# A change to a kernel

A Trainium2 kernel in raw Bass. Each change is traced through the code before it is run; then its result is given, and at the end why.

## The inputs

From the reference program:

~~~python
kernel_name = 'mk_vit_tower_cls_d1_tok_img4096_r4_869221'
~~~

The reference program's inputs, by name, type and shape:

~~~text
x: float32 [32, 128, 64, 2]
cls_tok: float32 [1, 1, 1024]
L0_tok_log_dt: float32 [128]
L0_tok_B: float32 [128, 64, 2]
L0_tok_inv_A_real: float32 [128, 64]
L0_tok_A_imag: float32 [128, 64]
L0_attn_Wq: float32 [1024, 1024]
L0_attn_Wk: float32 [256, 1024]
L0_attn_Wv: float32 [256, 1024]
L0_attn_Wo: float32 [1024, 1024]
L0_ffn_w: float32 [1024, 1024]
L0_ffn_b: float32 [1024]
~~~

## The kernel

This version passes the check below. Parts that the changes do not touch are left out, as marked.

~~~python
from contextlib import ExitStack
from dataclasses import dataclass
import math
from typing import Any
import numpy as np
import concourse.bass as bass
from concourse import mybir
F32 = mybir.dt.float32
F32R = mybir.dt.float32r
BF16 = mybir.dt.bfloat16
I32 = mybir.dt.int32
ALU = mybir.AluOpType
ACT = mybir.ActivationFunctionType
AX = mybir.AxisListType
P = 128
NB = 32
NH = 128
NS = 64
L = 1024
JB = 8
PB = L // JB
HEADS, HKV, DH = 32, 8, 32
GQ = HEADS // HKV
HALVES = HEADS // 16
EC = L // P
KV = HKV * DH
QKV = L + 2 * KV
NBLK = QKV // 512
# ... lines 29 to 34 left out
NCP = NH // CP
# ... lines 36 to 71 left out
def shifted(tile, k):
    m, p = tile
    q = p + k
    return m + q // 2, q % 2
def number(tile):
    return 2 * tile[0] + tile[1]
def nth(tile):
    return number(tile) + 1
def fixed(tile):
    return isinstance(tile[0], int)
def at(tile, n):
    return fixed(tile) and number(tile) == n
def exists(tile, count):
    return not fixed(tile) or 0 <= number(tile) < count
def has_rows(tile):
    return not fixed(tile) or -1 <= number(tile) < NB
def last_rows(tile):
    return at(tile, -1)
def at_least(eng, sem, value):
    if isinstance(value, int) and value <= 0:
        return
    eng.wait_ge(sem, value)
def columns(shape, dtype):
    return int(np.prod(shape)) * mybir.dt.size(dtype) // 4
ARENA = 52016
W_BLOCK = 2 * EC * BK
MIX = (
# ... lines 99 to 111 left out
MIX_LOOP = (("yb", 8192, (2, CP, PB), F32), ("ho", 44096, (2, CH, 2 * PB), F32), ("cls_sb", 48192, (L,), F32))
WEIGHTS = tuple((f"w_{part}{b}", W_BLOCK * b + EC * BK * i, (EC, BK), F32R)
                for b in range(NBLK) for i, part in enumerate(("hi", "lo")))
RAW = (("raw2", 31808, (4, L), F32), ("raw1", 35904, (4, L), F32), ("raw0", 40000, (4, L), F32))
W_PREP = (("w_raw", 36928, (4, L), F32), ("wq", 50496, (2, L), BF16))
ATTENTION = (
    ("xT_hi", 24576, (2, EC, P + 2), F32R), ("xT_lo", 26656, (2, EC, P + 2), F32R),
    ("hbuf", 28736, (2, L), F32), ("xn", 30784, (L,), F32), ("sm", 31808, (2, GQ, P), F32),
    ("qT", 32832, (HALVES, GQ, P), F32), ("kT", 33856, (2, HALVES, P), F32), ("v_sb", 34368, (2, KV), F32),
# ... lines 121 to 127 stand in the diff
    ("ya", 6144, (2, L), F32), ("wo_hi", 8192, (EC, L), F32R), ("wo_lo", 16384, (EC, L), F32R),
    ("cT_hi", 24576, (2, EC, P), F32R), ("cT_lo", 26624, (2, EC, P), F32R), ("ctx_in", 28736, (2, L), F32),
    ("h_in0", 30784, (L,), F32), ("bias_sb", 32832, (L,), F32),
# ... lines 131 to 135 left out
def overlaid(nc, ctx, *layouts):
    tensors = {}
    for i, layout in enumerate(layouts):
        with ExitStack() as placed:
            end = 0
            for name, first, shape, dtype in layout:
                assert first >= end and first % 8 == 0, name
                if first > end:
                    placed.enter_context(nc.sbuf_tensor(f"gap{i}_{end}", [P, first - end], F32))
# ... lines 145 to 147 left out
    ctx.enter_context(nc.sbuf_tensor("arena", [P, ARENA], F32))
    return tensors
def overlaid_banks(nc, ctx, *layouts):
# ... lines 151 to 155 left out
    ctx.enter_context(nc.psum_tensor("banks", [P, 8, BK], F32))
# ... lines 157 to 177 left out
def mix_stage(nc, ctx, x, log_dt, B, inv_A, A_im, consts, h_dram, sbuf, psum, cst, ident_b, half_c, less_magic,
# ... lines 179 to 181 left out
    def sem(name):
        return ctx.enter_context(nc.semaphore("mix_" + name))
# ... lines 184 to 194 left out
    ps = [psum[f"mix_ps{i}"] for i in range(OUT_BANKS)]
    g_ps = psum["mix_g"]
    ident = cst[:, C_ID:C_ID + P]
# ... lines 198 to 209 left out
    turned = sem("turned")
# ... lines 211 to 226 left out
    def sync(sp, load_cls, load_last_rows):
        sp.dma_start(o["x"][:, 0:NS], inv_A).then_inc(in_loaded, 16)
        sp.dma_start(o["x"][:, NS:NS + 1], log_dt.rearrange("(h a) -> h a", a=1)).then_inc(in_loaded, 16)
        sp.dma_start(aim[:], A_im).then_inc(in_loaded, 16)
        sp.dma_start(cst[:], consts[:, 0:C_KEEP]).then_inc(cst_loaded, 16)
        sp.dma_start(cst_mix[:], consts[:, C_KEEP:C_ALL]).then_inc(cst_loaded, 16)
        for r in range(XR):
            sp.dma_start(xin[:, 4 * r:4 * r + 4], x[4 * r:4 * r + 4].rearrange("c h n r -> h c n r")
                         ).then_inc(x_loaded[r], 16)
        sp.dma_start(bin_[:], B).then_inc(b_loaded, 16)
        load_next(sp)
        for k in range(NCP):
            for half in range(2):
                if (k, half) == (0, 1):
                    sp.wait_ge(products, 1)
                    load_cls(sp)
                sp.wait_ge(rows_out, unit(k, half, PAIRS))
                if (k, half) == (NCP - 1, 1):
                    load_last_rows(sp, ho[:, half, CH - 1, :], range(0, 2))
                for j in range(JB // 2):
                    h0 = k * CP + half * CH
                    sp.dma_start(h_dram[0:NB, h0:h0 + CH, 2 * j * PB:2 * (j + 1) * PB],
                                 ho[NB * j:NB * j + NB, half, :, :]).then_inc(rows_stored[half], 16)
# ... lines 250 to 278 left out
        for r, (kind, i) in enumerate(TURNS):
# ... lines 280 to 387 left out
    def vector(v):
# ... lines 389 to 393 left out
        V = nc.vector
# ... lines 395 to 498 left out
        for k in range(1, NCP):
            coefficients(k, 0)
            powers(k)
            if k + 1 < NCP:
# ... lines 503 to 511 stand in the diff
    TAIL = (-1, 1)
    def sem(name):
        return ctx.enter_context(nc.semaphore("att_" + name))
# ... lines 515 to 517 left out
    ident = cst[:, C_ID:C_ID + P]
    cls_sb, w_raw, wq, wq8 = sbuf["cls_sb"], sbuf["w_raw"], sbuf["wq"], sbuf["wq8"]
    xT_hi, xT_lo, hbuf, xn, sm = sbuf["xT_hi"], sbuf["xT_lo"], sbuf["hbuf"], sbuf["xn"], sbuf["sm"]
# ... lines 521 to 530 stand in the diff
    h_end_in = sem("h_end_in")
    v0_out = shared["v0_out"]
# ... lines 533 to 537 left out
    turned = sem("turned")
    hi_done = sem("hi_done")
    lo_done = sem("lo_done")
    ROUNDS = [("w", i) for i in range(EC)] + [("x", i) for i in range(XROUNDS)] + \
             [("w", i) for i in range(EC, NBLK * EC)]
    R_MIX, R_ALL = EC, len(ROUNDS)
# ... lines 544 to 549 left out
    quantised = sem("quantised")
    w_turned = sem("w_turned")
    w_stored = sem("w_stored")
    scales_out = shared["scales_out"]
# ... lines 554 to 556 left out
    rstd_ready = sem("rstd_ready")
    xn_ready = sem("xn_ready")
    x_turned = sem("x_turned")
    x_hi = sem("x_hi")
    x_lo = sem("x_lo")
    projected = sem("projected")
    v_stored = shared["v_stored"]
    rot_ready = sem("rot_ready")
    rope_ready = shared["rope_ready"]
# ... lines 566 to 568 left out
    q_stored = sem("q_stored")
    scored = sem("scored")
    masked = shared["masked"]
    negmax_ready = sem("negmax_ready")
    exp_done = sem("exp_done")
# ... lines 574 to 582 stand in the diff
    rest_out = shared["rest_out"]
    def group_at(t, s, lag):
        return (shifted(t, -1), s - lag) if s >= lag else (shifted(t, -2), s - lag + STEPS)
    def rounds_at(t, s):
        if at(t, -2):
            return {0: range(8, 12), 2: range(12, 14), 5: range(14, 16), 7: range(16, 18)}.get(s, ())
        if at(t, -1) and s < 4:
# ... lines 590 to 596 stand in the diff
        if at(t, -1):
            return {5: 0}.get(s)
# ... lines 599 to 612 left out
        return ()
    def wo_rounds_at(t, s):
# ... lines 615 to 621 stand in the diff
        body((0, 0))
        body((0, 1))
# ... lines 624 to 632 left out
    def load_cls(sp):
        sp.dma_start(cls_sb[:], cls.rearrange("a b e -> (a b) e").to_broadcast([P, L])).then_inc(cls_in, 16)
    def load_last_rows(eng, rows, parts):
        eng.wait_ge(rows_out, 8 * NCP)
# ... lines 637 to 648 stand in the diff
                         .rearrange("a t e -> (a t) e"), ctxo[:, half, :]).then_inc(ctx_stored[half], 16)
        def store_ml(b):
            sp.wait_ge(exp_done, STEPS * number(b) + STEPS)
            sp.dma_start(ml_dram[bass.ds(number(b), 1)], ml[P - 1:P, b[1]].rearrange("p s h -> p (s h)")
                         ).then_inc(ml_stored[b[1]], 16)
        def load_w_pair(i):
            if i < 2:
                sp.wait_ge(turned, R_RAW1)
# ... lines 657 to 665 stand in the diff
                sp.dma_start(h_dram[NB, NB:P], cls.rearrange("a b e -> (a b) e").to_broadcast([P - NB, L])
                             ).then_inc(rest_out, 16)
                sp.dma_start(h_dram[NB, 0:NB], h_dram[0:NB, P - 1, :]).then_inc(rest_out, 16)
# ... lines 669 to 690 stand in the diff
            sp.wait_ge(h_stored[half], 16 * JB // 2 * NCP)
        iterations(sp, body)
    def gpsimd(pool):
        G = nc.gpsimd
# ... lines 695 to 697 left out
        def rope_sum(t, blk):
            cols = KV if blk == 0 else BK
            rows = slice(0, NB if last_rows(t) else P)
# ... lines 701 to 703 left out
            elif blk == 0:
                at_least(pool, k_turned, number(t))
                dst = rsk[:]
            else:
# ... lines 708 to 713 stand in the diff
            G.tensor_tensor(pr[:, g % 4], pr[:, g % 4], ri[:, g % 2, :].unsqueeze(2).to_broadcast([P, GQ, P]),
                            ALU.mult).then_inc(p_ready, 1)
        def save_ctx(b, half):
            pool.wait_ge(ctx_ready, 2 * number(b) + half + 1)
            G.tensor_copy(c_end[:, GQ * half:GQ * half + GQ, bass.ds(number(b), 1)],
                          ctxo[:, half, :].rearrange("p (q k) -> p q k", q=GQ)[:, :, P - 1:P]
                          ).then_inc(ctx_saved, 1)
        def body(t):
# ... lines 722 to 729 stand in the diff
                if s == 1 and has_rows(b):
# ... lines 731 to 744 stand in the diff
    def pe_round(pe, r):
        kind, i = ROUNDS[r]
        if r == 0:
            pe.wait_ge(products, 2 * NCP)
# ... lines 749 to 757 left out
        bank = ps[r % 4 + (4 if r < R_MIX else 0)]
# ... lines 759 to 763 left out
    def tensor(pe, turn_wo, project_first):
        PARTS = ((xT_hi, w_hi), (xT_hi, w_lo), (xT_lo, w_hi))
        def project(t, n0, n1):
            for n in range(n0, n1):
# ... lines 768 to 785 left out
                mm = nc.tensor.matmul(bank[:], x_part[:, t[1], e, tok:tok + P], w_part[blk][:, e, :],
                                      start=(r == 0), stop=(r == EC * 3 - 1))
                if r == EC * 3 - 1:
                    mm.then_inc(projected, 1)
        def turn_k(t):
# ... lines 791 to 797 stand in the diff
            mm.then_inc(k_turned, 1)
# ... lines 799 to 805 stand in the diff
                    pe.wait_ge(x_lo, 2 * nth(b) + 4)
            else:
                pe.wait_ge(q_stored, 2 * u + 1)
            for q in range(GQ):
                mm = nc.tensor.transpose(Y_BANK[:, q * P:(q + 1) * P], rsq[:, q * P:(q + 1) * P], ident)
            mm.then_inc(q_turned, 1)
# ... lines 812 to 818 stand in the diff
                                         xn[:, (4 * r + q) * P:(4 * r + q + 1) * P], ident)
            mm.then_inc(x_turned, 1)
        def turn_w(u):
            pe.wait_ge(quantised, u + 1)
# ... lines 823 to 831 left out
            for i in range(EC):
                mm = nc.tensor.transpose(bank[:, i * P:(i + 1) * P], wq[:, u % 2, i * P:(i + 1) * P], ident_b[:])
            mm.then_inc(w_turned, 1)
        def scores(b, half):
            at_least(pe, masked, STEPS * number(b) + 4 * half)
            pe.wait_ge(q_stored, 2 * number(b) + half + 1)
            pe.wait_ge(k_stored, number(b) + 1)
            if at(b, 0) and half == 0:
                pe.wait_ge(w_stored, 6)
            for q in range(GQ):
                for j in range(4):
                    rows = slice(DH * j, DH * (j + 1))
# ... lines 844 to 900 stand in the diff
                    turn_w(u)
                if has_rows(t):
# ... lines 903 to 911 left out
    def act_round(act, r):
        kind, i = ROUNDS[r]
# ... lines 914 to 916 left out
        bank = ps[r % 4 + (4 if r < R_MIX else 0)]
        if kind == "x":
            nc.scalar.copy(xT_hi[:, :, 4 * i:4 * i + 4, 0],
                           bank[:].rearrange("p (c k) -> p c k", c=4)[:, :, 0].unsqueeze(1)
# ... lines 921 to 927 stand in the diff
                           ).then_inc(k_stored, 1)
        def store_q(t, half):
            act.wait_ge(q_turned, 2 * number(t) + half + 1)
            nc.scalar.copy(qT[:, half], Y_BANK[:].rearrange("p (q k) -> p q k", q=GQ)).then_inc(q_stored, 1)
# ... lines 932 to 939 left out
            a.then_inc(exp_done, 1)
        def split_x(n, r):
# ... lines 942 to 959 stand in the diff
            nc.scalar.activation(wq[:, u % 2, :], w_raw[:, u % 4, :], ACT.Identity, bias=less_magic[:]
                                 ).then_inc(quantised, 1)
# ... lines 962 to 965 left out
        def body(t):
            b, c, n = shifted(t, -1), shifted(t, -2), shifted(t, 1)
            for s in range(STEPS):
# ... lines 969 to 994 stand in the diff
                    store_w(u)
                for u in w_quantise_at(t, s):
# ... lines 997 to 1001 left out
    def vector(v, lower_wo, split_first):
        V = nc.vector
        def lower_round(r):
            kind, i = ROUNDS[r]
# ... lines 1006 to 1015 left out
        def statistics(n):
# ... lines 1017 to 1021 left out
            rows = slice(0, NB if last_rows(n) else P)
            for q in range(2):
                V.bn_stats(st[rows, q, :], hbuf[rows, n[1], q * BK:(q + 1) * BK]).then_inc(stats, 1)
            v.wait_ge(stats, 2 * u + 2)
            V.memset(gate[:], 0.0)
# ... lines 1027 to 1039 stand in the diff
            v.wait_ge(x_hi, 2 * nth(n) + r + 1)
            V.tensor_tensor(xT_lo[:, n[1], 4 * r:4 * r + 4, 1:WHOLE],
# ... lines 1042 to 1044 left out
        def rotate(t, blk):
# ... lines 1046 to 1048 left out
            rows = slice(0, P)
            if last_rows(t):
                cos, sin = (C_EK, C_EK + DH) if blk == 0 else (C_EQ, C_EQ + DH)
                rows = slice(0, NB)
            count = rows.stop
            bank = PROJ[(t[1] + blk) % 2][rows, 0:heads * DH].rearrange("p (h d) -> p h d", d=DH)
# ... lines 1055 to 1061 left out
            V.tensor_tensor(b[:, :, 0:hd], bank[:, :, hd:DH],
                            cst[rows, sin:sin + hd].unsqueeze(1).to_broadcast([count, heads, hd]), ALU.mult)
# ... lines 1064 to 1078 stand in the diff
            at_least(v, exp_done, n - 1)
            V.tensor_tensor(sm[:, g % 2], S_BANK[g % 4][:].rearrange("p (q k) -> p q k", q=GQ),
                            cst[:, C_MASK:C_MASK + P].unsqueeze(1).to_broadcast([P, GQ, P]),
# ... lines 1082 to 1107 left out
        def body(t):
            b, n = shifted(t, -1), shifted(t, 1)
            for s in range(STEPS):
# ... lines 1111 to 1116 stand in the diff
                if exists(d, NB):
                    mask(d, g)
# ... lines 1119 to 1122 left out
                    lower_round(r)
                if s == 1 and has_rows(n):
# ... lines 1125 to 1134 stand in the diff
                if i is not None:
                    round_w(i)
# ... lines 1137 to 1168 left out
def ffn_stage(nc, ctx, bias, h_dram, ctx_dram, tail_dram, v0_dram, scale_dram, ml_dram, out, sbuf, psum, cst, ident_b, half_c,
# ... lines 1170 to 1173 left out
    def sem(name):
        return ctx.enter_context(nc.semaphore("ffn_" + name))
    wo_raw, wo_hi, wo_lo, wq8 = sbuf["wo_raw"], sbuf["wo_hi"], sbuf["wo_lo"], sbuf["wq8"]
    w_scale, bias_sb, ctx_in = sbuf["w_scale"], sbuf["bias_sb"], sbuf["ctx_in"]
    h_in = [sbuf["h_in0"], sbuf["h_in1"]]
    cT_hi, cT_lo, h1, hb, xn, xr = sbuf["cT_hi"], sbuf["cT_lo"], sbuf["h1"], sbuf["hb"], sbuf["f_xn"], sbuf["xr"]
    ya, yo, xq, xqT = sbuf["ya"], sbuf["yo"], sbuf["xq"], sbuf["xqT"]
    prod, ctx_end, c_end = sbuf["prod"], sbuf["ctx_end"], sbuf["c_end"]
    q_end, k_end, v_end = sbuf["q_end"], sbuf["k_end"], sbuf["v_end"]
    ml_end, s_end, nm_end, e_end, w_end = sbuf["ml_end"], sbuf["s_end"], sbuf["nm_end"], sbuf["e_end"], sbuf["w_end"]
    st, mv, ve, rstd, gate, xm, xs, xi = small_sb
    ident = cst[:, C_ID:C_ID + P]
    C_BANK = [psum["ffn_c0"], psum["ffn_c1"]]
    Y_BANK = [psum["ffn_y0"], psum["ffn_y1"]]
    O_BANK = [psum["ffn_o0"], psum["ffn_o1"]]
# ... lines 1189 to 1195 left out
    h_loaded = [sem(f"h_loaded{i}") for i in range(2)]
# ... lines 1197 to 1205 left out
    rstd_ready = sem("rstd_ready")
# ... lines 1207 to 1219 left out
    c_end_turned = sem("c_end_turned")
    end_link = sem("end_link")
# ... lines 1222 to 1228 stand in the diff
    def last_rows(t):
        return at(t, NB)
# ... lines 1231 to 1244 left out
    def load_ctx(sp, n):
        if not fixed(n) or number(n) >= 2:
            sp.wait_ge(c_lo, 2 * number(n) - 2)
        if not last_rows(n):
            for half in range(2):
                sp.wait_ge(ctx_stored[half], 16 * (number(n) + 1))
        src = tail_dram if last_rows(n) else ctx_dram[bass.ds(number(n), 1)].rearrange("a t e -> (a t) e")
        sp.dma_start(ctx_in[:, n[1], :], src).then_inc(ctx_loaded[n[1]], 16)
    def load_h(sp, n):
        if not fixed(n) or number(n) >= 2:
            sp.wait_ge(resid, 2 * number(n) - 2)
        sp.dma_start(h_in[n[1]][:], h_dram[bass.ds(number(n), 1)].rearrange("a t e -> (a t) e")
                     ).then_inc(h_loaded[n[1]], 16)
# ... lines 1258 to 1266 stand in the diff
        sp.dma_start(w_scale[:], scale_dram.to_broadcast([P, L])).then_inc(scales_in, 16)
        sp.wait_ge(scored, 2 * NB)
        sp.dma_start(bias_sb[:], bias.rearrange("(a o) -> a o", a=1).to_broadcast([P, L])).then_inc(bias_in, 16)
    def sync(sp):
        def store(c):
            sp.wait_ge(out_ready, number(c) + 1)
            if last_rows(c):
                for p in range(2):
                    sp.wait_ge(out_stored[p], 16 * NB // 2)
                sp.dma_start(out[:, P, :], yo[0:NB, c[1], :]).then_inc(out_stored[c[1]], 16)
                sp.dma_start(out[:, 0, :], yo[NB:2 * NB, c[1], :]).then_inc(out_stored[c[1]], 16)
            else:
                sp.dma_start(out[bass.ds(number(c), 1), 1:P + 1, :].rearrange("a t e -> (a t) e"),
                             yo[:, c[1], :]).then_inc(out_stored[c[1]], 16)
        def body(t):
            if exists(shifted(t, 2), NT):
                load_ctx(sp, shifted(t, 2))
            if exists(shifted(t, 1), NT) and not at(t, 0):
                load_h(sp, shifted(t, 1))
            if exists(shifted(t, -2), NT):
                store(shifted(t, -2))
            if at(t, 2):
                sp.wait_ge(v0_out, 16)
                for q in range(GQ):
                    sp.dma_start(tail_dram[NB:P].rearrange("t (g q d) -> t g q d", g=HKV, q=GQ)[:, :, q, :],
                                 v0_dram.rearrange("o (g d) -> o g d", g=HKV).to_broadcast([P - NB, HKV, DH])
                                 ).then_inc(rest_out, 16)
            if at(t, 3):
# ... lines 1295 to 1300 stand in the diff
        iterations(sp, body)
        for p in range(2):
            sp.wait_ge(out_stored[p], 16 * ((NT + 1 - p) // 2 + (p == NB % 2)))
# ... lines 1304 to 1384 left out
    def tensor(pe):
# ... lines 1386 to 1412 left out
        def body(t):
# ... lines 1414 to 1425 left out
            if exists(c, NT):
                dense_layer(c, 0)
# ... lines 1428 to 1434 stand in the diff
        def body(t):
            c, n = shifted(t, -1), shifted(t, 1)
            if exists(n, NT) and not last_rows(n):
                upper_ctx(act, n)
            if exists(c, NT):
                act.wait_ge(xq_turned, number(c) + 1)
                nc.scalar.copy(xqT[:, c[1], :, :].rearrange("p c k -> p (c k)"), psb[:]).then_inc(xq_stored, 1)
            if last_rows(n):
                upper_ctx(act, n)
            if at(t, 1):
                act.wait_ge(end_args, 1)
                nc.scalar.activation(e_end[0:NB], w_end[0:NB], ACT.Exp).then_inc(end_exp, 1)
        iterations(act, body)
    def vector(v):
        V = nc.vector
# ... lines 1450 to 1561 left out
    return Engines(sync, gpsimd, tensor, scalar, vector), load_first, load_scales, turn_wo, project_first, copy_wo, lower_wo, \
        upper_first, lower_first
# ... lines 1564 to 1569 stand in the diff
    scale_dram = nc.dram_tensor("w_scales", (1, L), F32, kind="Internal").ap()
    with ExitStack() as ctx:
        sbuf = overlaid(nc, ctx, MIX, MIX_LOOP, WEIGHTS, RAW, W_PREP, ATTENTION, WO_RAW, FFN)
        psum = overlaid_banks(
# ... lines 1574 to 1578 left out
        def sb(name, shape, dt=F32):
            return ctx.enter_context(nc.sbuf_tensor(name, [P] + list(shape), dt))
        def sem(name):
            return ctx.enter_context(nc.semaphore(name))
        cst = sb("cst", (C_KEEP,))
        ident_b = sb("ident_b", (P,), BF16)
        half_c = sb("half_c", (1,))
        less_magic = sb("less_magic", (1,))
        att_small = (sb("ml", (2, 2, HEADS)), sb("ri", (2, GQ)), sb("st", (2, 6)), sb("mv", (2,)), sb("ve", (1,)),
                     sb("rstd", (1,)), sb("gate", (1,)), sb("wmax", (EC,)), sb("wsc", (EC,)), sb("winv", (EC,)))
        ffn_small = (sb("ffn_st", (2, 6)), sb("ffn_mv", (2,)), sb("ffn_ve", (1,)), sb("ffn_rstd", (1,)),
                     sb("ffn_gate", (1,)), sb("xm", (1,)), sb("xs", (2, 1)), sb("xi", (1,)))
        raw_in = [sem(f"raw_in{i}") for i in range(NBLK)]
        wo_in = [sem(f"wo_in{i}") for i in range(2)]
        h_stored = [sem(f"h_stored{i}") for i in range(2)]
# ... lines 1594 to 1602 stand in the diff
            sp.dma_start(raw0[:, 0:2, :], Wk.rearrange("(t p) e -> p t e", p=P)).then_inc(raw_in[0], 16)
            sp.dma_start(raw0[:, 2:4, :], Wv.rearrange("(t p) e -> p t e", p=P)).then_inc(raw_in[0], 16)
# ... lines 1605 to 1609 left out
        def load_wo(sp):
            for b in range(2):
                sp.dma_start(sbuf["wo_raw"][:, 4 * b:4 * b + 4, :],
                             Wo[b * BK:(b + 1) * BK, :].rearrange("(t p) f -> p t f", p=P)).then_inc(wo_in[b], 16)
        def load_w(sp, rows, i):
            return sp.dma_start(rows, w[2 * i * P:2 * (i + 1) * P, :].rearrange("(t p) i -> p t i", p=P))
# ... lines 1616 to 1623 stand in the diff
        with nc.Block() as block:
# ... lines 1625 to 1631 stand in the diff
                mix.gpsimd(pool)
                att.gpsimd(pool)
                ffn.gpsimd(pool)
            @block.tensor
            def _(pe):
                mix.tensor(pe, lambda i: turn_first(pe, i))
                att.tensor(pe, turn_wo, project_first)
                ffn.tensor(pe)
# ... lines 1640 to 1646 stand in the diff
                mix.vector(v)
                att.vector(v, lower_wo, lower_first)
# ... lines 1649 to 1665 left out
~~~

## The check

Each version is built for the chip and then run in the instruction-level simulator with its race detector on. The run must end, and the outputs must be finite and agree with the reference within bounds. A version can fail by a data race, a semaphore race, a deadlock, NaN or inf, wrong values, a read of memory that it has not written, or a refusal by the build. The simulator fills memory that was never written with NaN and refuses most reads of bytes that still belong to an earlier tile. The race detector takes semaphore waits and drains, with what follows from them, as order. Queue order serves between TensorE's matmuls and transposes, except in the row-tile case below; on another engine it does not order a compute instruction's write after an earlier compute instruction's read, whatever the distance. It also counts as data races, when nothing orders them, two engines on one PSUM bank and 32-partition quadrant, reads included; two matmuls from different row tiles of one tiling mode into one bank and quadrant; and two Pool instructions in which different Q7 cores both read or both write the same 16 partitions, the cores being counted from each operand's start partition. A wait on an engine's compute instruction covers its earlier compute instructions. Most reads of SBUF or PSUM bytes last written under another tensor's name are refused, padding included.

## Change 1, to the kernel above

~~~diff
--- before.py
+++ after.py
@@ -121,7 +121,8 @@
     ("pr", 34880, (4, GQ, P), F32), ("pT", 36928, (HALVES, 4, GQ * P), F32), ("ctxo", 41024, (HALVES, GQ * P), F32),
     ("ra", 42048, (BK,), F32), ("rb", 42560, (BK,), F32), ("rsq", 43072, (BK,), F32), ("rsk", 43584, (KV,), F32),
     ("c_end", 43840, (EC, P), F32), ("q_end", 44864, (L,), F32), ("k_end", 45888, (KV,), F32),
-    ("v_end", 46144, (KV,), F32), ("wq8", 46400, (EC, L), BF16))
+    ("v_end", 46144, (KV,), F32), ("wq8", 46400, (EC, L), BF16),
+    ("pB", 50496, (2, 4, GQ, DH), F32), ("v_new", 51520, (KV,), F32))
 WO_RAW = (("wo_raw", 0, (EC, L), F32),)
 FFN = (
     ("h1", 0, (2, L), F32), ("hb", 2048, (2, L), F32), ("f_xn", 4096, (L,), F32), ("xr", 5120, (L,), F32),
@@ -503,9 +504,8 @@
                 whole(k + 1)
             coefficients(k, 1)
     return Engines(sync, gpsimd, tensor, scalar, vector)
-def attention_stage(nc, ctx, cls, h_dram, ctx_dram, tail_dram, ml_dram, v0_dram, scale_dram, sbuf, psum, small_sb, cst,
-                    ident_b, half_c, less_magic, h_stored, products, rows_out, powers_ready, raw_in, load_wo,
-                    load_w, shared):
+def attention_stage(nc, ctx, cls, h_dram, p_dram, ctx_dram, tail_dram, ml_dram, v0_dram, scale_dram, sbuf, psum, small_sb, cst,
+                    ident_b, half_c, less_magic, h_stored, products, rows_out, powers_ready, raw_in, load_w, shared):
     XROUNDS = EC * P // BK
     STEPS = HKV
     WHOLE = P + 1
@@ -521,10 +521,11 @@
     qT, kT, v_sb, pr, pT, ctxo = sbuf["qT"], sbuf["kT"], sbuf["v_sb"], sbuf["pr"], sbuf["pT"], sbuf["ctxo"]
     ra, rb, rsq, rsk, c_end = sbuf["ra"], sbuf["rb"], sbuf["rsq"], sbuf["rsk"], sbuf["c_end"]
     q_end, k_end, v_end = sbuf["q_end"], sbuf["k_end"], sbuf["v_end"]
+    pB, v_new = sbuf["pB"], sbuf["v_new"]
     ml, ri, st, mv, ve, rstd, gate, wmax, wsc, winv = small_sb
     ps = [psum[f"att_ps{i}"] for i in range(8)]
     S_BANK = ps[0:4]
-    PT_BANK = ps[4]
+    C_BANK = ps[4]
     Y_BANK = ps[5]
     PROJ = [ps[6], ps[7]]
     h_loaded = [sem(f"h_loaded{i}") for i in range(2)]
@@ -574,9 +575,13 @@
     inverse_ready = sem("inverse_ready")
     p_ready = sem("p_ready")
     p_turned = shared["p_turned"]
-    p_stored = shared["p_stored"]
+    p_parted = shared["p_parted"]
+    p_whole = [sem(f"p_whole{i}") for i in range(HALVES)]
+    no_keys = sem("no_keys")
+    c_end_zero = sem("c_end_zero")
+    v_moved = sem("v_moved")
     weighed = shared["weighed"]
-    ctx_ready = sem("ctx_ready")
+    ctx_ready = shared["ctx_ready"]
     ctx_saved = shared["ctx_saved"]
     ctx_stored = shared["ctx_stored"]
     ml_stored = shared["ml_stored"]
@@ -590,7 +595,7 @@
             return range(18 + 2 * s, 20 + 2 * s)
         return ()
     def x_bank(n, r):
-        return PT_BANK if r == 1 and fixed(n) and nth(n) <= 2 else Y_BANK
+        return C_BANK if r == 1 and fixed(n) and nth(n) <= 2 else Y_BANK
     def heads_of(g):
         return slice(16 * (g // 4) + g % 4, 16 * (g // 4) + 16, 4)
     def w_round_at(t, s):
@@ -615,7 +620,7 @@
         n = STEPS if at(t, NB + 1) else 0
         return (2 * (s + n) - 2, 2 * (s + n) - 1) if at(t, NB) and s > 0 or at(t, NB + 1) and s == 0 else None
     def w_bank(u):
-        return S_BANK[u % 4] if u < 6 else PT_BANK
+        return S_BANK[u % 4] if u < 6 else C_BANK
     def iterations(eng, body):
         body((-1, 0))
         body((-1, 1))
@@ -637,12 +642,12 @@
         for j in parts:
             cols = L // GQ
             eng.dma_start(hbuf[0:NB, 1, j * cols:(j + 1) * cols], rows[NB * j:NB * j + NB]).then_inc(h_end_in, 16)
-    def sync(sp, load_first, load_scales):
-        def load(t):
-            if not at(t, 0):
-                sp.wait_ge(xn_ready, nth(t) - 1)
-            sp.dma_start(hbuf[:, t[1], :], h_dram[bass.ds(number(t), 1)].rearrange("a t e -> (a t) e")
-                         ).then_inc(h_loaded[t[1]], 16)
+    def load(eng, t):
+        if not at(t, 0):
+            eng.wait_ge(xn_ready, nth(t) - 1)
+        eng.dma_start(hbuf[:, t[1], :], h_dram[bass.ds(number(t), 1)].rearrange("a t e -> (a t) e")
+                      ).then_inc(h_loaded[t[1]], 16)
+    def sync(sp, load_scales):
         def store(b, half):
             sp.wait_ge(ctx_ready, 2 * number(b) + half + 1)
             sp.dma_start(ctx_dram[bass.ds(number(b), 1), :, half * BK:(half + 1) * BK]
@@ -657,9 +662,29 @@
             else:
                 sp.wait_ge(quantised, 2 * i - 2)
             load_w(sp, w_raw[:, 2 * (i % 2):2 * (i % 2) + 2, :], i).then_inc(w_in[i % 2], 16)
+        def no_later_keys():
+            sp.wait_ge(c_end_zero, 1)
+            for k, q in ((2, 0), (3, 0), (3, 1)):
+                sp.dma_start(p_dram[:, DH * k:DH * (k + 1), q, :].rearrange("g k f -> k g f"),
+                             c_end[DH * k:DH * (k + 1)]).then_inc(no_keys, 16)
+        def part_p(b, g):
+            sp.wait_ge(p_turned, STEPS * number(b) + g + 1)
+            for q in range(4):
+                keys = min(q + 2, 4)
+                sp.dma_start(p_dram[g].rearrange("(k d) q f -> q d k f", k=4)[q, :, 0:keys],
+                             pB[DH * q:DH * (q + 1), g % 2, 0:keys].rearrange("d k h f -> d k (h f)")
+                             ).then_inc(p_parted[g % 2], 16)
+        def whole_p(b, g):
+            if at(b, 0) and g == 0:
+                sp.wait_ge(quantised, EC)
+                sp.wait_ge(no_keys, 48)
+            sp.wait_ge(p_parted[g % 2], 256 * number(b) + 64 * (g // 2) + 64)
+            sp.dma_start(pT[:, g // 4, g % 4, :], p_dram[g].rearrange("k q f -> k (q f)")
+                         ).then_inc(p_whole[g // 4], 16)
         def body(t):
-            if exists(shifted(t, 2), NB):
-                load(shifted(t, 2))
+            c = shifted(t, -2)
+            if exists(shifted(t, 2), NB) and fixed(t) and number(t) <= 0:
+                load(sp, shifted(t, 2))
             if at(t, -2):
                 load_w_pair(0)
                 load_w_pair(1)
@@ -669,22 +694,27 @@
             if at(t, 0):
                 load_w_pair(2)
                 load_w_pair(3)
+                no_later_keys()
             if at(t, 1):
-                sp.wait_ge(v_stored, nth((0, 0)) + 1)
+                sp.wait_ge(v_moved, 1)
                 sp.dma_start(v0_dram, v_sb[0:1, 0, :]).then_inc(v0_out, 16)
             if at(t, 2):
                 sp.wait_ge(w_scaled, EC // 2)
                 with nc.allow_non_contiguous_dma(reason="1024 scales"):
                     sp.dma_start(scale_dram.rearrange("a (t p) -> (a p) t", p=P), wsc[:]).then_inc(scales_out, 16)
-            if at(t, NB - 1):
-                sp.wait_ge(projected, NBLK * nth(t) + 1)
-                load_wo(sp)
-            if at(t, NB):
-                load_first(sp)
-            if exists(shifted(t, -2), NB):
-                store_ml(shifted(t, -2))
-                store(shifted(t, -2), 0)
-                store(shifted(t, -2), 1)
+            for s in range(STEPS):
+                if s == 4 and exists(c, NB):
+                    store(c, 0)
+                d, g = group_at(t, s, 4)
+                if exists(d, NB):
+                    part_p(d, g)
+                d, g = group_at(t, s, 5)
+                if exists(d, NB):
+                    whole_p(d, g)
+                if s == 1 and exists(c, NB):
+                    store_ml(c)
+                if s == 7 and exists(c, NB):
+                    store(c, 1)
             if at(t, NB):
                 load_scales(sp)
         for half in range(2):
@@ -708,6 +738,11 @@
                 at_least(pool, q_turned, 2 * number(t) + blk - 1)
                 dst = rsq[:]
             G.tensor_tensor(dst, ra[rows, 0:cols], rb[rows, 0:cols], ALU.add).then_inc(rope_ready, 1)
+        def normalise(n):
+            G.tensor_scalar(xn[:], hbuf[:, n[1], :], mv[:, 0:1], rstd[:], ALU.subtract, ALU.mult
+                            ).then_inc(xn_ready, 1)
+        def move_v(t):
+            G.tensor_copy(v_sb[:, t[1], :], v_new[:]).then_inc(v_moved, 1)
         def normalise_p(b, g):
             n = STEPS * number(b) + g
             pool.wait_ge(inverse_ready, n + 1)
@@ -722,8 +757,16 @@
             b, c, n = shifted(t, -1), shifted(t, -2), shifted(t, 1)
             if at(t, -1):
                 pool.wait_ge(xn_ready, 1)
-                G.memset(c_end[:], 0.0)
+                G.memset(c_end[:], 0.0).then_inc(c_end_zero, 1)
             for s in range(STEPS):
+                if s == 2 and exists(b, NB):
+                    pool.wait_ge(v_stored, nth(b) + 1)
+                    if not fixed(b) or number(b) >= 2:
+                        pool.wait_ge(weighed, 2 * (number(b) - 1))
+                        pool.wait_ge(v0_out, 16)
+                if s == 3 and has_rows(n) and not last_rows(n):
+                    pool.wait_ge(rstd_ready, nth(n) + 1)
+                    pool.wait_ge(x_turned, 2 * nth(n))
                 d, g = group_at(t, s, 3)
                 if exists(d, NB):
                     normalise_p(d, g)
@@ -731,14 +774,18 @@
                     rope_sum(b, 2)
                 if s == 2 and has_rows(n):
                     inverse_deviation(n)
-                if s == 3 and exists(c, NB):
-                    save_ctx(c, 0)
+                if s == 2 and exists(b, NB):
+                    move_v(b)
+                if s == 3 and has_rows(n) and not last_rows(n):
+                    normalise(n)
                 if s == 4 and has_rows(t):
                     rope_sum(t, 0)
-                if s == 5 and exists(c, NB):
-                    save_ctx(c, 1)
+                if s == 4 and exists(c, NB):
+                    save_ctx(c, 0)
                 if s == 7 and has_rows(t):
                     rope_sum(t, 1)
+                if s == 7 and exists(c, NB):
+                    save_ctx(c, 1)
         pool.wait_ge(cls_var_ready, 1)
         G.tensor_tensor(rstd[:], ve[:], half_c[:], ALU.pow).then_inc(cls_rstd_ready, 1)
         iterations(pool, body)
@@ -791,7 +838,6 @@
             u = number(t)
             pe.wait_ge(rope_ready, NBLK * nth(t) + 1)
             at_least(pe, q_stored, 2 * u)
-            at_least(pe, ctx_ready, 2 * u - 2)
             pe.wait_ge(x_lo, 2 * nth(t) + 2)
             for a in range(HALVES):
                 mm = nc.tensor.transpose(Y_BANK[:, a * P:(a + 1) * P], rsk[:, a * P:(a + 1) * P], ident)
@@ -799,7 +845,6 @@
         def turn_q(b, half):
             u = number(b)
             pe.wait_ge(rope_ready, NBLK * nth(b) + 2 + half)
-            at_least(pe, ctx_ready, 2 * u - 2 + half)
             if half == 0:
                 pe.wait_ge(k_stored, u + 1)
                 if exists(shifted(b, 1), NB):
@@ -812,7 +857,6 @@
         def turn_x(n, r):
             pe.wait_ge(xn_ready, nth(n) + 1)
             at_least(pe, x_lo, 2 * nth(n) + (r if x_bank(n, r) is Y_BANK else 0))
-            at_least(pe, ctx_ready, 2 * number(n) - 4)
             at_least(pe, k_stored, number(n))
             for q in range(4):
                 mm = nc.tensor.transpose(x_bank(n, r)[:, q * P:(q + 1) * P],
@@ -844,57 +888,44 @@
                     mm = nc.tensor.matmul(S_BANK[j][:, q * P:(q + 1) * P], qT[rows, half, q, :],
                                           kT[rows, b[1], half, :], start=True, stop=True)
             mm.then_inc(scored, 1)
-        def turn_p(b, g):
-            n = STEPS * number(b) + g
-            pe.wait_ge(p_ready, n + 1)
-            at_least(pe, p_stored, n)
-            if at(b, 0) and g == 0:
-                pe.wait_ge(w_stored, EC)
-            for q in range(GQ):
-                mm = nc.tensor.transpose(PT_BANK[:, q * P:(q + 1) * P], pr[:, g % 4, q, :], ident)
-            mm.then_inc(p_turned, 1)
         def weigh(b, half):
             u = number(b)
-            pe.wait_ge(p_stored, STEPS * u + 4 * half + 4)
-            pe.wait_ge(v_stored, nth(b) + 1)
+            if at(b, 0) and half == 0:
+                pe.wait_ge(w_stored, EC)
+            pe.wait_ge(p_whole[half], 64 * (u + 1))
+            pe.wait_ge(v_moved, u + 1)
             at_least(pe, ctx_ready, 2 * u + half)
-            if exists(shifted(b, 1), NB):
-                pe.wait_ge(q_stored, 2 * u + 3 + half)
-            else:
-                pe.wait_ge(q_stored, 2 * u + 2)
             for j in range(4):
                 g = 4 * half + j
                 for q in range(GQ):
-                    mm = nc.tensor.matmul(Y_BANK[DH * q:DH * (q + 1), j * P:(j + 1) * P],
+                    mm = nc.tensor.matmul(C_BANK[DH * q:DH * (q + 1), j * P:(j + 1) * P],
                                           v_sb[:, b[1], g * DH:(g + 1) * DH],
-                                          pT[:, half, j, q * P:(q + 1) * P], start=True, stop=True)
+                                          pT[:, half, j, :].rearrange("p (a h f) -> p h a f", a=4, h=GQ)[:, q],
+                                          start=True, stop=True)
             mm.then_inc(weighed, 1)
         def body(t):
             b, c, n = shifted(t, -1), shifted(t, -2), shifted(t, 1)
             per_step = NBLK * EC * 3 // STEPS
             ahead = 4
             for s in range(STEPS):
+                if s % 4 == 1 and exists(b, NB):
+                    scores(b, s // 4)
+                if s == 5 and exists(t, NB):
+                    turn_k(t)
                 if has_rows(t):
                     project(t, s * per_step, s * per_step + ahead)
-                if s % 4 == 1 and exists(b, NB):
-                    scores(b, s // 4)
-                d, g = group_at(t, s, 4)
-                if exists(d, NB):
-                    turn_p(d, g)
                 if s == 0 and exists(b, NB):
                     turn_q(b, 0)
-                if s == 2 and exists(c, NB):
-                    weigh(c, 0)
                 if s == 3 and exists(b, NB):
                     turn_q(b, 1)
-                if s == 4 and exists(c, NB):
-                    weigh(c, 1)
-                if s == 5 and exists(t, NB):
-                    turn_k(t)
+                if s == 3 and exists(c, NB):
+                    weigh(c, 0)
                 if s == 6 and has_rows(n):
                     turn_x(n, 0)
                 if s == 7 and has_rows(n):
                     turn_x(n, 1)
+                if s == 7 and exists(c, NB):
+                    weigh(c, 1)
                 for r in rounds_at(t, s):
                     pe_round(pe, r)
                 for u in w_turns_at(t, s):
@@ -921,7 +952,7 @@
                            .to_broadcast([P, 2, 4])).then_inc(hi_done, 1)
         else:
             nc.scalar.copy(w_hi[i // EC][:, i % EC, :], bank[:]).then_inc(hi_done, 1)
-    def scalar(act, copy_wo, split_first):
+    def scalar(act, copy_wo, split_first, load_wo, load_first):
         def store_k(t):
             act.wait_ge(k_turned, number(t) + 1)
             nc.scalar.copy(kT[:, t[1]], Y_BANK[:, 0:HALVES * P].rearrange("p (a k) -> p a k", a=HALVES)
@@ -942,18 +973,22 @@
             act.wait_ge(x_turned, 2 * nth(n) + r + 1)
             nc.scalar.copy(xT_hi[:, n[1], 4 * r:4 * r + 4, 1:WHOLE],
                            x_bank(n, r)[:].rearrange("p (c k) -> p c k", c=4)).then_inc(x_hi, 1)
-        def store_p(b, g):
-            if at(b, 0) and g == 0:
-                act.wait_ge(quantised, EC)
-            act.wait_ge(p_turned, STEPS * number(b) + g + 1)
-            at_least(act, weighed, 2 * number(b) + g // 4 - 1)
-            nc.scalar.copy(pT[:, g // 4, g % 4, :], PT_BANK[:]).then_inc(p_stored, 1)
+        def store_v(t):
+            bank = PROJ[t[1]]
+            act.wait_ge(rot_ready, NBLK * nth(t) + 1)
+            if last_rows(t):
+                for half in range(2):
+                    act.wait_ge(h_stored[half], 16 * JB // 2 * NCP)
+                nc.scalar.copy(v_end[0:NB], bank[0:NB, KV:2 * KV]).then_inc(v_stored, 1)
+                return
+            at_least(act, v_moved, number(t))
+            nc.scalar.copy(v_new[:], bank[:, KV:2 * KV]).then_inc(v_stored, 1)
         def context(b, half):
             u = 2 * number(b) + half
             act.wait_ge(weighed, u + 1)
             at_least(act, ctx_stored[half], 16 * number(b))
             at_least(act, ctx_saved, u - 1)
-            nc.scalar.copy(ctxo[:, half, :], Y_BANK[:]).then_inc(ctx_ready, 1)
+            nc.scalar.copy(ctxo[:, half, :], C_BANK[:]).then_inc(ctx_ready, 1)
         def quantise_w(u):
             act.wait_ge(w_rounded, u + 1)
             at_least(act, w_turned, u - 1)
@@ -969,26 +1004,31 @@
                 if wo_rounds_at(t, s):
                     copy_wo(act, wo_rounds_at(t, s)[0])
                     copy_wo(act, wo_rounds_at(t, s)[1])
-                d, g = group_at(t, s, 4)
-                if exists(d, NB):
-                    store_p(d, g)
+                if s == 0 and exists(shifted(t, 2), NB) and not (fixed(t) and number(t) <= 0):
+                    load(act, shifted(t, 2))
                 if s == 0 and exists(b, NB):
                     store_q(b, 0)
                 if s == 0 and at(t, NB):
                     act.wait_ge(projected, NBLK * (NB + 1))
+                    load_first(act)
                     split_first(act)
-                if s == 2 and exists(c, NB):
-                    context(c, 0)
                 if s == 3 and exists(b, NB):
                     store_q(b, 1)
-                if s == 4 and exists(c, NB):
-                    context(c, 1)
+                if s == 3 and exists(c, NB):
+                    context(c, 0)
+                if s == 3 and at(t, NB - 1):
+                    act.wait_ge(projected, NBLK * nth(t) + 1)
+                    load_wo(act)
+                if s == 4 and has_rows(t):
+                    store_v(t)
                 if s == 5 and exists(t, NB):
                     store_k(t)
                 if s == 6 and has_rows(n):
                     split_x(n, 0)
                 if s == 7 and has_rows(n):
                     split_x(n, 1)
+                if s == 7 and exists(c, NB):
+                    context(c, 1)
                 for r in rounds_at(t, s):
                     act_round(act, r)
                 for u in w_turns_at(t, s):
@@ -1027,13 +1067,10 @@
             V.bn_aggr(mv[rows], st[rows].rearrange("p a b -> p (a b)")).then_inc(aggr, 1)
             v.wait_ge(aggr, u + 1)
             V.tensor_scalar(ve[rows], mv[rows, 1:2], 1e-5, None, ALU.add).then_inc(var_ready, 1)
-        def normalise(n):
-            u = nth(n)
-            v.wait_ge(rstd_ready, u + 1)
-            at_least(v, x_turned, 2 * u)
-            if last_rows(n):
-                v.wait_ge(turned, R_MIX + XROUNDS)
-            rows = slice(0, NB if last_rows(n) else P)
+        def normalise_last_rows(n):
+            v.wait_ge(rstd_ready, 1)
+            v.wait_ge(turned, R_MIX + XROUNDS)
+            rows = slice(0, NB)
             V.tensor_scalar(xn[rows], hbuf[rows, n[1], :], mv[rows, 0:1], rstd[rows], ALU.subtract, ALU.mult
                             ).then_inc(xn_ready, 1)
         def split_x(n, r):
@@ -1064,15 +1101,14 @@
             V.tensor_tensor(b[:, :, hd:DH], bank[:, :, 0:hd],
                             cst[rows, sin + hd:sin + DH].unsqueeze(1).to_broadcast([count, heads, hd]),
                             ALU.mult).then_inc(rot_ready, 1)
-        def store_v(t):
-            bank = PROJ[t[1]]
-            if last_rows(t):
-                V.tensor_copy(v_end[0:NB], bank[0:NB, KV:2 * KV]).then_inc(v_stored, 1)
-                return
-            if not fixed(t) or number(t) >= 2:
-                v.wait_ge(weighed, 2 * (number(t) - 1))
-                v.wait_ge(v0_out, 16)
-            V.tensor_copy(v_sb[:, t[1], :], bank[:, KV:2 * KV]).then_inc(v_stored, 1)
+        def part_turned(b, g):
+            n = STEPS * number(b) + g
+            v.wait_ge(p_ready, n + 1)
+            at_least(v, p_parted[g % 2], 256 * number(b) + 64 * (g // 2))
+            if at(b, 0) and g == 0:
+                v.wait_ge(w_turned, EC)
+            V.transpose(pB[:, g % 2].rearrange("p k h f -> p h k f"),
+                        pr[:, g % 4].rearrange("p h (k f) -> p h k f", k=4)).then_inc(p_turned, 1)
         def mask(b, g):
             n = STEPS * number(b) + g
             v.wait_ge(scored, 2 * number(b) + g // 4 + 1)
@@ -1111,6 +1147,9 @@
                 d, g = group_at(t, s, 3)
                 if exists(d, NB):
                     inverse(d, g)
+                d, g = group_at(t, s, 4)
+                if exists(d, NB):
+                    part_turned(d, g)
                 if s == 7 and has_rows(n):
                     split_x(n, 0)
                 d, g = group_at(t, s, 1)
@@ -1125,10 +1164,8 @@
                     statistics(n)
                 if s == 3 and has_rows(t):
                     rotate(t, 0)
-                if s == 4 and has_rows(t):
-                    store_v(t)
-                if s == 4 and has_rows(n):
-                    normalise(n)
+                if s == 4 and last_rows(n):
+                    normalise_last_rows(n)
                 if s == 6 and has_rows(t):
                     rotate(t, 1)
                 i = w_round_at(t, s)
@@ -1222,7 +1259,8 @@
     end_args = sem("end_args")
     end_exp = sem("end_exp")
     end_ready = sem("end_ready")
-    weighed, masked, p_stored, p_turned = shared["weighed"], shared["masked"], shared["p_stored"], shared["p_turned"]
+    weighed, masked, p_parted, p_turned = shared["weighed"], shared["masked"], shared["p_parted"], shared["p_turned"]
+    ctx_ready = shared["ctx_ready"]
     ctx_stored, ctx_saved, ml_stored = shared["ctx_stored"], shared["ctx_saved"], shared["ml_stored"]
     rest_out, scales_out, v_stored = shared["rest_out"], shared["scales_out"], shared["v_stored"]
     v0_out = shared["v0_out"]
@@ -1258,9 +1296,9 @@
     def load_first(sp):
         sp.wait_ge(xn_ready, NB + 1)
         sp.wait_ge(x_turned, 2 * NB + 2)
-        for t in ((0, 0), (0, 1)):
-            load_ctx(sp, t)
-            load_h(sp, t)
+        load_ctx(sp, (0, 0))
+        load_h(sp, (0, 0))
+        load_ctx(sp, (0, 1))
     def load_scales(sp):
         sp.wait_ge(rope_ready, NBLK * (NB + 1))
         sp.wait_ge(scales_out, 16)
@@ -1295,6 +1333,9 @@
                 sp.wait_ge(end_ready, 1)
                 sp.dma_start(tail_dram[0:NB], ctx_end[0:NB]).then_inc(rest_out, 16)
                 sp.wait_ge(rest_out, 16 * (3 + GQ))
+        for i in range(2):
+            sp.wait_ge(p_parted[i], 256 * NB)
+        load_h(sp, (0, 1))
         for i in range(2):
             sp.wait_ge(ml_stored[i], 16 * NB // 2)
         sp.dma_start(ml_end[0:NB].rearrange("p s h -> p (s h)"), ml_dram).then_inc(ml_in, 16)
@@ -1428,7 +1469,7 @@
                 dense_layer(c, 1)
             if at(t, 2):
                 turn_c_end()
-        pe.wait_ge(p_stored, 8 * NB)
+        pe.wait_ge(ctx_ready, 2 * NB)
         pe.wait_ge(masked, 8 * NB)
         iterations(pe, body)
     def scalar(act):
@@ -1564,6 +1605,7 @@
 def program(nc, x, cls_tok, log_dt, B, inv_A, A_im, Wq, Wk, Wv, Wo, w, bias, consts, out):
     h_dram = nc.dram_tensor("h_rows", (NB + 1, P, L), F32, kind="Internal").ap()
     ctx_dram = nc.dram_tensor("ctx_turned", (NB, P, L), F32, kind="Internal").ap()
+    p_dram = nc.dram_tensor("p_blocks", (HKV, P, 4, P), F32, kind="Internal").ap()
     tail_dram = nc.dram_tensor("ctx_last_rows", (P, L), F32, kind="Internal").ap()
     ml_dram = nc.dram_tensor("softmax_last_rows", (NB, 2 * HEADS), F32, kind="Internal").ap()
     v0_dram = nc.dram_tensor("cls_value", (1, KV), F32, kind="Internal").ap()
@@ -1594,9 +1636,10 @@
         products = sem("mix_products")
         rows_out = sem("mix_rows_out")
         powers_ready = sem("mix_powers_ready")
-        shared = {name: sem(name) for name in ("v_stored", "rope_ready", "masked", "p_turned", "p_stored", "weighed",
-                                               "ctx_saved", "rest_out", "scales_out", "v0_out")}
+        shared = {name: sem(name) for name in ("v_stored", "rope_ready", "masked", "p_turned", "weighed",
+                                               "ctx_ready", "ctx_saved", "rest_out", "scales_out", "v0_out")}
         shared["ctx_stored"] = [sem(f"ctx_stored{i}") for i in range(2)]
+        shared["p_parted"] = [sem(f"p_parted{i}") for i in range(2)]
         shared["ml_stored"] = [sem(f"ml_stored{i}") for i in range(2)]
         def load_qkv(sp):
             raw0 = sbuf["raw0"]
@@ -1616,8 +1659,8 @@
         mix = mix_stage(nc, ctx, x, log_dt, B, inv_A, A_im, consts, h_dram, sbuf, psum, cst, ident_b, half_c, less_magic,
                         h_stored, products, rows_out, powers_ready, load_qkv)
         att, turn_first, copy_first, load_cls, load_last_rows, x_turned, scored, rope_ready, xn_ready = attention_stage(
-            nc, ctx, cls_tok, h_dram, ctx_dram, tail_dram, ml_dram, v0_dram, scale_dram, sbuf, psum, att_small, cst,
-            ident_b, half_c, less_magic, h_stored, products, rows_out, powers_ready, raw_in, load_wo, load_w, shared)
+            nc, ctx, cls_tok, h_dram, p_dram, ctx_dram, tail_dram, ml_dram, v0_dram, scale_dram, sbuf, psum, att_small, cst,
+            ident_b, half_c, less_magic, h_stored, products, rows_out, powers_ready, raw_in, load_w, shared)
         ffn, load_first, load_scales, turn_wo, project_first, copy_wo, lower_wo, upper_first, lower_first = ffn_stage(
             nc, ctx, bias, h_dram, ctx_dram, tail_dram, v0_dram, scale_dram, ml_dram, out, sbuf, psum, cst, ident_b, half_c,
             ffn_small, wo_in, shared, x_turned, scored, rope_ready, xn_ready)
@@ -1625,7 +1668,7 @@
             @block.sync
             def _(sp):
                 mix.sync(sp, load_cls, load_last_rows)
-                att.sync(sp, load_first, load_scales)
+                att.sync(sp, load_scales)
                 ffn.sync(sp)
             @block.gpsimd
             def _(pool):
@@ -1640,7 +1683,7 @@
             @block.scalar
             def _(act):
                 mix.scalar(act, lambda i: copy_first(act, i), load_last_rows)
-                att.scalar(act, copy_wo, upper_first)
+                att.scalar(act, copy_wo, upper_first, load_wo, load_first)
                 ffn.scalar(act)
             @block.vector
             def _(v):
~~~

### Trace

1. Hunks in order.
 - Layout: pB at 50496 and v_new at 51520.
 - Signature and names: p_dram in, load_wo out. PT_BANK becomes C_BANK (ps[4]).
 - Semaphores: p_parted, p_whole, no_keys, c_end_zero and v_moved are new. p_stored goes, and ctx_ready becomes shared.
 - `load`: SP keeps rows 0..2, ACT takes rows 3 and up.
 - SP: no_later_keys, part_p and whole_p are added, and the stores move to steps 1, 4 and 7.
 - Pool: gains normalise and move_v. save_ctx moves to steps 4 and 7.
 - PE: loses turn_p and the ctx_ready waits on Y_BANK. weigh writes C_BANK at steps 3 and 7.
 - ACT: gains store_v, load_wo and load_first, and loses store_p.
 - DVE: gains part_turned, and loses normalise (except last rows) and store_v.
 - FFN: load_h((0,1)) follows p_parted, and PE waits on ctx_ready.

2. Space. wq8 starts at 46400 and takes 8*1024*2/4 = 4096 columns, ending at 50496. pB takes 2*4*4*32 = 1024, ending at 51520. v_new takes 256, ending at 51776, below 52016. All starts divide by 8.

3. pB lies on wq (50496, 1024 columns). Can DVE overwrite wq too early? The first part_turned waits `w_turned, EC`, after PE's last read of wq. Each transpose writes all of pB[:, g % 2], so part_p reads only bytes written under pB. A hang would need round_w after DVE's step 4 of t=1. The removed store_p held ACT at that step on `quantised, EC`, so the rounds belong before it. The exact schedule lines are left out.

4. The transposed layout. pr is [query, h, key]. After 32x32 blocks, pB[32q+d, k, h, f] holds query 32q+f and key 32k+d. part_p stores it at p_dram row 32k+d, slot q, column (h f). whole_p gives pT[key, 128q+32h+f]. weigh views `(a h f) -> h a f` and picks h, which yields 128 queries in order. Shapes are [32, keys, 128] on both sides. VectorE transposes 32x32 blocks, as the Trainium skill's VectorE page states.

5. Unwritten blocks of p_dram. q=0 writes k=0,1; q=1 writes k=0..2; q=2,3 write all four. Missing are (2,0), (3,0) and (3,1), exactly the three zeroed from c_end. The zeros count 48, which whole_p(0,0) awaits. c_end is memset before c_end_zero. save_ctx rewrites it only after ctx_ready, which follows weighed, p_whole and therefore no_keys. Those blocks hold keys later than their queries; the mask constants are not printed, but names such as no_later_keys and the last-row softmax agree with a causal mask.

6. p_parted counts. Four DMAs of 16 give 64 per group, with four groups per parity, so 256 per row. whole_p(0,0) waits for 64, (0,1) for 64 on the other parity, (0,2) for 128, and (31,7) for 256*31+192+64 = 8192. When SP waits for group g it has issued at most g+1, which has the other parity, so no later DMA fills the count. part_turned(b,g) waits 256b+64(g//2), meaning group g-2 left pB. This meets the DMA page's warning about two DMAs in flight sharing one semaphore.

7. whole_p has no wait on weighed: can pT be overwritten while weigh reads it? whole_p(b,0) is at t=b+1, s=5. At s=4 of that trip SP ran store(b-1,0), waiting ctx_ready 2(b-1)+1, which follows weigh(b-1,0). For g=4 it is t=b+2, s=1, after store(b-1,1) at t=b+1, s=7. That order closes both halves. The first writes lie on w_raw and wait `quantised, EC`.

8. Reuse of p_dram[g]: part_p(b+1,0) is at t=b+2, s=4, after store(b,0), whose ctx_ready follows p_whole[0]. Groups 4..7 come at t=b+3 after store(b,1). p_whole reaches 64(b+1), and the next row's DMAs are not issued before its weigh.

9. normalise on Pool. Can DVE rewrite mv for row n while Pool reads it for n-1? statistics(n) runs on DVE at t=n-1, s=1. DVE's split_x(n-1,0), at t=n-2, s=7, waited on x_hi, which follows x_turned and xn_ready of row n-1. That also orders rstd through var_ready. xn is guarded by x_turned 2*nth(n), and hbuf by xn_ready in `load`. For n=0 Pool has waited xn_ready 1. ACT's first load (row 3) waits xn_ready 3, behind SP's earlier h_stored waits by that chain.

10. The V path. store_v waits rot_ready 3*nth+1, so ACT reads PROJ[t[1]] after DVE's rotate. The project waits are left out; v_stored still marks the last reader. v_new is reused after v_moved >= number(t). move_v(b) waits v_stored, then weighed 2(b-1), and v0_out from row 2. weigh waits v_moved u+1. v_end lies under old ho bytes, and ACT waits h_stored first.

11. PSUM. C_BANK: weigh waits ctx_ready 2u+half, so ACT's previous copy is done. The first waits w_stored EC, and x_bank use for rows up to 1 is covered by turn_k(1)'s x_lo wait. Y_BANK: turn_k waits q_stored 2u and x_lo, turn_q waits k_stored and x_lo 2*nth+4, and turn_x waits k_stored. Context no longer touches Y_BANK, so the removed ctx_ready waits guarded nothing that remains. Each clause has a surviving waiter.

12. Deadlock, middle trip t. Pool s=2 produces p_ready(c,7). DVE s=3 transposes it, SP s=3 parts it and s=4 reads it whole; PE s=7 weighs it. SP's s=4 store needs weigh(c,0) at PE s=3, whose last whole_p was at SP s=0. DVE s=6 needs part_p(b,0) from SP s=4. Pool's s=7 save_ctx needs PE s=7, which needs Pool s=3 only. ACT s=4 store_v needs v_moved t, from Pool s=2. No edge points backward.

13. Tail. load_wo waits projected 3*32+1 = 97, freeing weights block 0, which covers wo_raw (8192 columns). load_first waits xn_ready 33 and x_turned 66 before touching hbuf and xn bytes. load_h((0,1)) waits both p_parted at 8192, consistent with h_in1 on pB; its address is left out. At t=33 SP handles part_p(31,4..7) at steps 0..3. FFN's PE waits ctx_ready 64 = 2*32, the last copy of C_BANK.

14. Weighing: the riskiest access is whole_p's write of pT with no wait on weighed. The line that closes it is `sp.wait_ge(ctx_ready, 2 * number(b) + half + 1)` in the store moved to steps 4 and 7. No fault was found. What remains uncertain is the builder's acceptance of the 4-D fp32 transpose, and the left-out project and FFN waits. A pass is expected.

Verdict before the run: it passes the check (chance of passing: 77 in 100).

### Result

The version passed the check. It also gave the right result on a Trainium2 chip.

## Why change 1 passed

A near version failed with a data race:

~~~text
PsumBankConflict: PSUM bank conflict (core 0): DVE READ(att_ps7) and the earlier Activation READ(att_ps7) both use PSUM bank 7, partitions 0-31, and nothing orders them: the earlier instruction is Activation instruction #258 and engine DVE is only synchronized with Activation instructions through #257.
Prior Instruction I-5555 : ACT TensorCopy wait:S[h_stored1]>=512 out=[dt.float32@v_end_set:[[256, 32], [1, 256]]] in=[dt.float32@att_ps7_set+256:[[512, 32], [1, 256]]]  update:S[v_stored]++1
[cut]
~~~

From that version to this one:

~~~diff
--- before.py
+++ after.py
@@ -976,5 +976,5 @@
         def store_v(t):
             bank = PROJ[t[1]]
-            act.wait_ge(projected, NBLK * nth(t) + 1)
+            act.wait_ge(rot_ready, NBLK * nth(t) + 1)
             if last_rows(t):
                 for half in range(2):
~~~

The delicate place is the V read, now on ACT while DVE still rotates K. For one row, `rotate(t, 0)` and `store_v(t)` read the same bank: `PROJ[(t[1] + blk) % 2]` with blk 0 is `PROJ[t[1]]`. The message states the rule: a read on DVE and a read on ACT of one bank and the same partitions, with nothing ordering them, is a conflict. The PSUM page reports that such read pairs raise `PSUM_COLLISION` on trn2 too.

The near version waited `projected, NBLK * nth(t) + 1`, which shows only that PE had filled the bank. Its run flags I-5555, ACT's copy into `v_end` from `att_ps7`, against a DVE read. The row is the tail, `TAIL = (-1, 1)`, whose `PROJ[1]` is `ps[7]`. The DVE partner is not named; it is likely `rotate(t, 0)`.

This version waits `rot_ready, NBLK * nth(t) + 1`. `rotate` ends with the printed increment of `rot_ready`, and a wait on it covers the earlier DVE reads in the same call. With nth 0 for the tail the value is 1; with 32 for row 31 it is 97. Before the change both reads ran on DVE, so no second engine was involved. The later refill of the bank rests on PE waits that are left out.

The trace in hindsight. The forecast was right. Step 10 decided it: it names the `rot_ready` wait and places ACT's read of `PROJ[t[1]]` after DVE's rotate, though it does not say that two reads alone conflict. Step 12 is false in "which needs Pool s=3 only": PE's `turn_k(t)` at s=5 comes first and waits `rope_ready`, from Pool's `rope_sum(t, 0)` at s=4. That is still before Pool's s=7, so no cycle follows. Steps 3, 9, 10 and 13 lean partly on left-out lines: the quantise schedule, the `h_loaded` waits, project waits and the address of `h_in1`. The pass settles that the build accepts the 4-D transpose, and the chip's right result supports the layout of step 4.

To carry over. When one of two reads of one PSUM bank and quadrant moves from VectorE to ScalarE, check that one of them waits on the other reader's completion, and not only on the matmul that filled the bank.
